# A change to a kernel

A Trainium2 kernel in raw Bass. Each change is traced through the code before it is run; then its result is given, and at the end why.

## The inputs

From the reference program:

~~~python
kernel_name = 'mk_gnn_preln_d4_gnn_r32_7aa908'
~~~

The reference program's inputs, by name, type and shape:

~~~text
x: float32 [1024, 128]
src: int32 [16384]
dst: int32 [16384]
edge_weight: float32 [16384]
L0_gnn_Wm1: float32 [256, 256]
L0_gnn_bm1: float32 [256]
L0_gnn_Wm2: float32 [256, 256]
L0_gnn_bm2: float32 [256]
L0_gnn_Wn1: float32 [512, 512]
L0_gnn_bn1: float32 [512]
L0_gnn_Wn2: float32 [512, 128]
L0_gnn_bn2: float32 [128]
L1_gnn_W0: float32 [128, 128]
L1_gnn_a_src0: float32 [4, 32]
L1_gnn_a_dst0: float32 [4, 32]
L1_gnn_b0: float32 [128]
L1_gnn_W1: float32 [128, 128]
L1_gnn_a_src1: float32 [4, 32]
L1_gnn_a_dst1: float32 [4, 32]
L1_gnn_b1: float32 [128]
L1_gnn_W2: float32 [128, 128]
L1_gnn_a_src2: float32 [4, 32]
L1_gnn_a_dst2: float32 [4, 32]
L1_gnn_b2: float32 [128]
L1_gnn_ln0_g: float32 [128]
L1_gnn_ln0_b: float32 [128]
L1_gnn_ln1_g: float32 [128]
L1_gnn_ln1_b: float32 [128]
L2_gnn_W: float32 [128, 128]
L2_gnn_b: float32 [128]
L3_gnn_W1: float32 [128, 128]
L3_gnn_b1: float32 [128]
L3_gnn_W2: float32 [128, 128]
L3_gnn_b2: float32 [128]
~~~

## The kernel

This version passes the check below. Parts that the changes do not touch are left out, as marked.

~~~python
from contextlib import ExitStack
import concourse.bass as bass
from concourse import mybir
from concourse.alu_op_type import AluOpType as ALU
P = 128
N, E, D = 1024, 16384, 128
NB = N // P
T = E // P
F2 = 2 * D
PAIR = 2 * P
NPAIR = E // PAIR + NB
NCH = 2 * NPAIR
NASK = NPAIR + 2
RAMPED = (1, 3, 5)
SHARED = ("ln1", "ln4", "ln5")
SOON = 8
HEADS, C = 4, 32
CAP = 10
LN_EPS = 1e-5
SLOPE = 0.2
FRAC = 1.0 / 1024.0
FAR = -1e30
BANK = 512
fp32, bf16, fp16 = mybir.dt.float32, mybir.dt.bfloat16, mybir.dt.float16
i32, u32, i16, u8 = mybir.dt.int32, mybir.dt.uint32, mybir.dt.int16, mybir.dt.uint8
ACT = mybir.ActivationFunctionType
AX = mybir.AxisListType
class Chain:
    def __init__(self, eng, sem):
        self.eng, self.sem, self.count, self.base = eng, sem, 0, 0
    def __call__(self, ins):
        ins.then_inc(self.sem, 1)
        self.count += 1
        self.eng.wait_ge(self.sem, self.base + self.count)
def gnn_kernel(nc, I, out):
    ctx = ExitStack()
    with ctx:
        sems = {}
        def S(name):
            if name not in sems:
                sems[name] = ctx.enter_context(nc.semaphore(name))
            return sems[name]
        def sb(name, shape, dt=fp32):
            return ctx.enter_context(nc.sbuf_tensor(name, shape, dt))
        PS = ctx.enter_context(nc.psum_tensor("PS", [P, 8 * BANK], fp32))
        def bank(k, n=1):
            return PS[:, k * BANK:(k + n) * BANK]
# ... lines 48 to 51 left out
        before = sb("before", [P, P])
        beforeb = sb("beforeb", [P, P], bf16)
        notbefb = sb("notbefb", [P, P], bf16)
        ones = sb("ones", [P, P])
        onesb = sb("onesb", [P, P], bf16)
        x = sb("x", [P, NB, D])
        srci = sb("srci", [P, T], i32)
        dsti = sb("dsti", [P, T], i32)
        carried = sb("carried", [P, 2, T])
        key, ew = carried[:, 0, :], carried[:, 1, :]
        Wm1 = sb("Wm1", [P, 2, F2])
        Wm2 = sb("Wm2", [P, 2, F2])
        bm1 = sb("bm1", [P, F2])
        bm2 = sb("bm2", [P, F2])
        h = sb("h", [P, NB, D + 1])
        hn = sb("hn", [P, NB, D])
# ... lines 68 to 78 left out
        BT = sb("BT", [P, NB, N])
        bflat = BT[:].rearrange("p b n -> p (b n)")
        PQ = bflat[:, NB * N // 2:NB * N].rearrange("p (b t f) -> p b t f", b=NB, t=2)
# ... lines 82 to 84 left out
        H = sb("H", [P, NB, T])
# ... lines 86 to 97 left out
        RING = 4
        m2s = sb("m2s", [P, 2, F2])
        OHlo = m2s[:].rearrange("p k f -> p (k f)").rearrange("p (r n) -> p r n", r=RING)
        KV = sb("KV", [P, RING, 2, NCH])
# ... lines 102 to 115 left out
        FEW = 32
        rngf = sb("rngf", [FEW, 2, NPAIR])
        rngi = sb("rngi", [FEW, NPAIR], i32)
        nfrom = sb("nfrom", [FEW, NPAIR])
        falling = sb("falling", [P, NB])
# ... lines 121 to 123 left out
        MS = sb("MS", [P, 2, F2])
# ... lines 125 to 134 left out
        CT = sb("CT", [P, NB, N], i16)
        sqj = sb("sqj", [P, D])
        cntf = sb("cntf", [P, N])
        zeros = hn[:].rearrange("p b f -> p (b f)").bitcast(bf16)
        SKT = sb("SKT", [P, NB, N], bf16)
        SLOTS = 4
        G = bflat[:, NB * N * 3 // 4:NB * N].rearrange("p (s k f) -> p s k f", s=SLOTS, k=2)
        srow = bflat[:, 0:NB * N * 3 // 4].bitcast(u8)[:, 0:NCH * P]
        Pp = SKT[:].rearrange("p b n -> p (b n)")[:, 0:NB * 3 * F2].rearrange("p (b j f) -> p b j f", b=NB, j=3)
        OHsT = KV[:].rearrange("p r k c -> p (r k c)").bitcast(bf16)[:, 0:SLOTS * PAIR]\
            .rearrange("p (s e) -> p s e", s=SLOTS)
        pid1 = sb("pid1", [P, 1])
        srcT = sb("srcT", [P, 2, P], u8)
        pblk = sb("pblk", [FEW, 2, NPAIR])
        pblki = sb("pblki", [FEW, 1], i32)
        Stab = nc.dram_tensor("Stab", [NCH, P], u8, kind="Internal").ap()
        Qtab = nc.dram_tensor("Qtab", [N, F2], fp32, kind="Internal").ap()
        Wtab = nc.dram_tensor("Wtab", [N, N], fp32, kind="Internal").ap()
# ... lines 153 to 157 left out
        SK = n1T[:].rearrange("p m n -> p (m n)").bitcast(bf16).rearrange("p (b n) -> p b n", b=NB)
# ... lines 159 to 163 left out
        EXT = D + 2 * HEADS
# ... lines 165 to 172 left out
        HX = sb("HX", [P, NB, HEADS, C + 1])
        AL = sb("AL", [P, NB, 2 * HEADS])
# ... lines 175 to 188 left out
        TT = [H[:].rearrange("p b t -> p (b t)"), cs[:].rearrange("p b t -> p (b t)")]
        EC = [Wn1[:, 2 * i:2 * i + 2, :].rearrange("p k n -> p (k n)") for i in range(2)] + [cntf[:], hnT[:]]
        drow = [msum[:, 0, :], msum[:, 1, :], TT[0], TT[1]]
        LNC = BT
        tile = lambda hd, j: bank(2 * (j % 2) if hd < HEADS - 1 else (0, 4, 2)[j % 3], 2)
        Apart = lambda k: Apad[:, :, 0:4 * P].rearrange("p u (i c) -> p u i c", c=P)[:, :, :, k]
        Awide = Apad[:].rearrange("p u c -> p (u c)")
        ramped = lambda n: n // NB % HEADS < HEADS - 1 and n % NB in RAMPED
        ramps = [sum(ramped(i) for i in range(n + 1)) for n in range(3 * HEADS * NB)]
        maxes = [n + 1 - ramps[n] for n in range(3 * HEADS * NB)]
        halved = lambda t: t.rearrange("p (u i) -> p u i", u=2)
        junk = [OHd[:, i, 0:N] for i in range(2)]
        OT = KV[:].rearrange("p r k c -> p (r k c)")[0:C + 1, 0:N]
        Y = hn
# ... lines 203 to 206 left out
        HP = msum[:].rearrange("p i n -> p (i n)").bitcast(bf16)[:, 0:3 * NB * (D + 1)]\
# ... lines 208 to 212 left out
        def last_pair(eng, b):
            return eng.value_load(tabs[0:1, NB + b:NB + b + 1], min_val=1, max_val=NPAIR - 1)
        block = ctx.enter_context(nc.Block())
        @block.sync
        def _(eng):
# ... lines 218 to 225 left out
            for l in range(3):
                eng.dma_start(Wg[:, l, :], I[f"L1_gnn_W{l}"]).then_inc(S("wg_loaded"), 16)
                for i, a in enumerate(("src", "dst")):
                    eng.dma_start(acol[:, l, i:i + 1], I[f"L1_gnn_a_{a}{l}"].rearrange("h (c o) -> (h c) o", o=1))\
                       .then_inc(S("wg_loaded"), 16)
# ... lines 231 to 275 left out
        def _(eng):
# ... lines 277 to 285 left out
            g.tensor_scalar(identb[:], iota[:, 0:P], pid[:], None, ALU.is_equal)
            g.tensor_scalar(beforeb[:], iota[:, 0:P], pid[:], None, ALU.is_gt)
            g.tensor_scalar(notbefb[:], iota[:, 0:P], pid[:], None, ALU.is_le)
            g.memset(onesb[:], 1.0)
            g.tensor_scalar(pid1[:], pid[:], 1.0, None, ALU.add)
            g.memset(zb[:], 0.0)
# ... lines 292 to 308 left out
            def parts(to, value):
                split(g.tensor_copy(to[0:32], value[0:32]))
                for rows, less in ((slice(32, 64), 1), (slice(64, 128), 2)):
                    for again in range(less):
                        split(g.tensor_copy(to[rows], value[rows]))
                        split(g.tensor_tensor(value[rows], value[rows], to[rows], ALU.subtract))
                    split(g.tensor_copy(to[rows], value[rows]))
# ... lines 316 to 337 left out
            def gather(p):
                if p >= SLOTS:
                    eng.wait_ge(S("msg_ready"), p - SLOTS + 1)
                for k in range(2):
                    g.indirect_dma_start(
                        out=G[:, p % SLOTS, k, :], out_offset=None, in_=Qtab,
                        in_offset=bass.IndirectOffsetOnAxis(ap=gidx[:, p, k:k + 1], axis=0),
                    ).then_inc(S(f"slot{p % SLOTS}_landed"), 16)
            def turned(p):
                if p == 0:
                    eng.wait_ge(S("sources_soon"), 16)
                if p == SOON:
                    eng.wait_ge(S("sources_later"), 16)
                if p >= SLOTS:
                    eng.wait_ge(S("msg_ready"), p - SLOTS + 1)
                    eng.wait_ge(S("turned_onehots"), p - SLOTS + 1)
                g.tensor_scalar(OHsT[:, p % SLOTS, :], srow[:, min(p, NPAIR - 1) * PAIR:][:, 0:PAIR], pid1[:], None, ALU.is_equal)\
                    .then_inc(S("turned_onehots"), 1)
            def landed(p):
                eng.wait_ge(S(f"slot{p % SLOTS}_landed"), 32 * (p // SLOTS + 1))
                g.sem_inc(S("gathered"), 1)
            gather(0)
# ... lines 360 to 402 left out
        def _(eng):
            a = nc.scalar
            def layernorm(k):
                eng.wait_ge(S("ln_var"), int(k[2:]))
                a.activation(sd[:], ve[:], ACT.Sqrt).then_inc(S("ln_sd"), 1)
                if k in ("ln1", "ln2", "ln3"):
                    a.activation(warm[:], warm[:], ACT.Exp)
                if k in SHARED:
                    eng.wait_ge(S("ln_shifts"), SHARED.index(k) + 1)
                    for b in range(NB // 2, NB):
                        a.activation(h[:, b, 0:D], x[:, b, :], ACT.Relu, scale=rstd[:, b:b + 1], bias=rt[:, b:b + 1])\
                            .then_inc(S("ln_high"), 1)
# ... lines 415 to 442 left out
            def P_part(j):
                eng.wait_ge(S("P_rest"), j)
                a.activation(Pp[:, :, j, :], PQ[:, :, 0, :], ACT.Copy).then_inc(S("P_parts"), 1)
# ... lines 446 to 467 left out
            def scaled_onehots(g):
                for k in range(2):
                    for j in range(3):
                        a.activation(OHe[:, k, j, :], OHs[:, k, :], ACT.Copy, scale=sew[:, j, bass.ds(2 * g + k, 1)])
                eng.wait_ge(S("pair_done"), g + 1)
                a.activation(OHs32[:], OHs[:], ACT.Copy).then_inc(S("scaled_ready"), 1)
            g0, end = 0, last_pair(eng, 0)
            for b in range(NB):
                with eng.Fori(g0, end) as g:
                    eng.wait_ge(S("src_onehots"), g + 1)
                    eng.wait_ge(S("counts_added"), g + 1)
                    scaled_onehots(g)
                    eng.wait_ge(S("m2_biased"), g + 1)
# ... lines 481 to 487 left out
                a.activation(TT[b % 2], bank(2, 2), ACT.Copy).then_inc(S("weights_out"), 1)
                a.activation(msum[:, :, b * P:(b + 1) * P], bank(4)[:, 0:F2].rearrange("p (f n) -> p f n", f=2),
                             ACT.Copy)\
                    .then_inc(S("msum_out"), 1)
                g0, end = end, after
            for b in range(NB):
                eng.wait_ge(S("SKT_done"), b + 1)
# ... lines 495 to 512 left out
            def transposed(k, banks=0, **affine):
                for half in range(2):
                    eng.wait_ge(S(f"{k}_Tp"), half + 1)
                    a.activation(hT[:, half * BANK:(half + 1) * BANK], bank(banks + half),
                                 ACT.Relu if affine else ACT.Copy, **affine).then_inc(S(f"{k}_hT"), 1)
            layernorm("ln1")
            transposed("ln1", 6)
            for l in range(3):
                def distance_out(hd):
                    for half in range(2):
                        eng.wait_ge(S("drow_done"), 2 * (HEADS * l + hd) + half + 1)
                        a.activation(drow[hd][:, half * BANK:(half + 1) * BANK], bank(6 + half), ACT.Copy,
                                     scale=SLOPE - 1.0).then_inc(S("drow_out"), 1)
                distance_out(0)
                for i, nb in enumerate((3, 3, 2)):
                    eng.wait_ge(S("gat_ext_done"), 3 * l + i + 1)
                    ext = bank(i)[:, 0:nb * EXT].rearrange("p (b c) -> p b c", c=EXT)
# ... lines 530 to 534 left out
                def sums_out(hd):
                    eng.wait_ge(S("gat_pv"), HEADS * NB * l + NB * (hd + 1))
                    if l or hd:
                        eng.wait_ge(S("sumsT"), HEADS * l + hd)
                    for half in range(2 if hd < HEADS - 1 else 1):
                        a.activation(OT[:, half * BANK:(half + 1) * BANK],
                                     bank(6 + hd % 2)[half * P // 2:half * P // 2 + C + 1, :], ACT.Copy)\
                            .then_inc(S("sums"), 1)
                def ramp(hd, j):
                    n = HEADS * NB * l + NB * hd + j
                    if not ramped(n):
                        return
                    if n >= 2:
                        eng.wait_ge(S("gat_ec"), n - 1)
                    a.activation(tile(hd, j), drow[hd], ACT.Relu, bias=n8[:, j, hd:hd + 1]).then_inc(S("gat_ramp"), 1)
                eng.wait_ge(S("cols_ready"), l + 1)
                eng.wait_ge(S("banks_clear"), l + 1)
                for hd in range(HEADS):
# ... lines 553 to 556 left out
                    for j in range(NB):
# ... lines 558 to 564 left out
                        a.activation(EC[n % 4], tile(hd, j), ACT.Exp, bias=shift[:, j, hd:hd + 1])\
                            .then_inc(S("gat_ec"), 1)
                        if hd and j == 0:
                            sums_out(hd - 1)
                sums_out(HEADS - 1)
# ... lines 570 to 589 left out
            def entered(half):
                eng.wait_ge(S("wsum_done"), half + 1)
                a.activation(hT[:, half * BANK:(half + 1) * BANK], bank(4 + half), ACT.Copy).then_inc(S("ln5_hT"), 1)
            def hidden(half):
                eng.wait_ge(S("z_done"), half + 1)
                a.activation(zT[:, half * BANK:(half + 1) * BANK], bank(6 + half), ACT.Relu, bias=b31[:])\
                    .then_inc(S("z_ready"), 1)
# ... lines 597 to 600 left out
        def _(eng):
            v = nc.vector
            link = Chain(eng, S("vector_chain"))
            def link_all(send):
                for b in range(NB):
                    last = send(b)
                link(last)
            def layernorm(k, src, dst, relu=True):
# ... lines 609 to 620 left out
                for b in range(NB // 2 if relu else NB):
                    last = v.tensor_scalar(dst[:, b, 0:D], src[:, b, :], bmv[:, b, 0:1], rstd[:, b:b + 1],
                                           ALU.subtract, ALU.mult)
                    if not relu:
                        last.then_inc(S(f"{k}_h"), 1)
                    elif b % 2:
# ... lines 627 to 714 left out
            for k in range(2):
                last = v.tensor_scalar(OHs[:, k, :], iotaN[:, 0:P], srcl[:, k:k + 1], None, ALU.is_equal)
            last.then_inc(S("src_onehots"), 1)
            for k in range(2):
                v.tensor_scalar(OHd[:, k, 0:N], iotaN[:], dstf[:, k:k + 1], None, ALU.is_equal)
# ... lines 720 to 728 left out
            held = bank(6, 2)[0:FEW, :].rearrange("p (u n) -> p u n", u=2)[:, :, 0:NB // 2 * NPAIR]\
                .rearrange("p u (b g) -> p u b g", g=NPAIR)
            for i, rank_of in enumerate((falling[0:FEW, :], iota[0:FEW, 1:NB + 1])):
                last = v.scalar_tensor_tensor(flags.rearrange("p (u b) g -> p u b g", u=2), held, 1.0,
                                              rank_of.unsqueeze(2).to_broadcast([FEW, NB, NPAIR])
# ... lines 734 to 736 left out
                    eng.wait_ge(S("blocks_read"), 1)
                else:
                    link(last)
                link(v.tensor_reduce(rngf[:, i, :], flags.rearrange("p b g -> p g b"), AX.X, ALU.max))
            eng.wait_ge(S("gathered"), 1)
            eng.wait_ge(S("pparts_done"), 1)
            v.tensor_tensor(MS[:], made, G[:, 0, :, :], ALU.add).then_inc(S("msg_ready"), 1)
            link(v.tensor_scalar(rngf[:, 1, :], rngf[:, 1, :], 1.0, -1.0, ALU.max, ALU.add))
            link(v.tensor_scalar(rngf[:, 0, :], rngf[:, 0, :], -1.0, float(NB), ALU.mult, ALU.add))
            link(v.tensor_tensor(rngf[:, 0, :], rngf[:, 0, :], rngf[:, 1, :], ALU.min))
            link(v.tensor_tensor(rngf[:, 1, :], rngf[:, 1, :], rngf[:, 0, :], ALU.subtract))
            link(v.tensor_scalar(rngf[:, 1, :], rngf[:, 1, :], 2.0, None, ALU.add))
            link(v.tensor_copy(rngi[:], rngf[:, 1, :]))
            link(v.tensor_scalar(rngi[:], rngi[:], 1, None, ALU.arith_shift_right))
            link(v.tensor_copy(rngf[:, 1, :], rngi[:]))
            link(v.tensor_scalar(nfrom[:], rngf[:, 1, :], -2.0, float(NB), ALU.mult, ALU.add))
            link(v.tensor_tensor(nfrom[:], nfrom[:], rngf[:, 0, :], ALU.min))
            link(v.tensor_scalar(rngf[:, 1, :], rngf[:, 1, :], 2.0, -1.0, ALU.mult, ALU.add))
            link(v.tensor_tensor(rngf[:, 1, :], rngf[:, 1, :], nfrom[:], ALU.add))
            eng.wait_ge(S("pair_blocks"), 1)
            link(v.tensor_tensor(rngf[:, 1, :], rngf[:, 1, :], pblk[:, 1, :], ALU.add))
            v.scalar_tensor_tensor(rngi[:], nfrom[:], float(NB), rngf[:, 1, :], ALU.mult, ALU.add)\
                .then_inc(S("spans"), 1)
            rankb = bank(4)[:, F2:2 * F2]
            def message(g):
                slot = g & (SLOTS - 1)
                eng.wait_ge(S("gathered"), g + 1)
                eng.wait_ge(S("t_done"), g)
                eng.wait_ge(S("pparts_done"), g + 1)
                v.tensor_tensor(MS[:].rearrange("p k f -> p (k f)"), bank(5),
                                G[:, bass.ds(slot, 1), :, :].rearrange("p o k f -> p (o k f)"),
                                ALU.add).then_inc(S("msg_ready"), 1)
            eng.wait_ge(S("gathered"), 2)
            eng.wait_ge(S("t_done"), 1)
            eng.wait_ge(S("pparts_done"), 2)
            v.tensor_tensor(MS[:], made, G[:, 1, :, :], ALU.add).then_inc(S("msg_ready"), 1)
            g0, end = 0, last_pair(eng, 0)
            for b in range(NB):
                with eng.Fori(g0, end) as g:
                    eng.wait_ge(S("ranks_restarted"), b + 1)
                    eng.wait_ge(S("ranks_done"), g + 1)
                    for k in range(2):
                        last = v.tensor_tensor_reduce(prod[:, k, :], OHs[:, k, :], rankb[:, k * P:(k + 1) * P],
                                                      -FRAC, 1.0 + CAP * FRAC, ALU.mult, ALU.add, rank[:, k:k + 1])
                    last.then_inc(S("ranks_read"), 1)
                    eng.wait_ge(S("ranks_read"), g + 1)
                    v.tensor_scalar(keepv[:], rank[:], 1.0, 1.0 + FRAC, ALU.max, ALU.min).then_inc(S("keep_ready"), 1)
                    eng.wait_ge(S("keep_ready"), g + 1)
                    for k in range(2):
                        last = v.tensor_scalar(OHc[:, k, :], OHs[:, k, :], keepv[:, k:k + 1], None, ALU.mult)
                    last.then_inc(S("counts_ready"), 1)
                    eng.wait_ge(S("m2_done"), g + 1)
                    v.tensor_tensor(m2s[:], bank(7).rearrange("p (k f) -> p k f", k=2),
                                    bm2[:].unsqueeze(1).to_broadcast([P, 2, F2]), ALU.add)\
                        .then_inc(S("m2_biased"), 1)
                    message(g + 2)
                    eng.wait_ge(S("ranks_added"), g + 1)
                    eng.wait_ge(S("scaled_ready"), g + 1)
                    eng.wait_ge(S("counts_ready"), g + 1)
                    for k in range(2):
                        last = v.tensor_scalar(OHs[:, k, :], iotaN[:, 0:P], srcl[:, bass.ds(2 * g + 2 + k, 1)], None,
                                               ALU.is_equal)
                    last.then_inc(S("src_onehots"), 1)
                    eng.wait_ge(S("counts_added"), g + 2)
                    for k in range(2):
                        v.tensor_scalar(OHd[:, k, 0:N], iotaN[:], dstf[:, bass.ds(2 * g + 2 + k, 1)], None, ALU.is_equal)
                after = last_pair(eng, b + 1) if b + 1 < NB else None
                eng.wait_ge(S("ranks_done"), end + 1)
                v.tensor_copy(cntf[:], bank(0, 2)).then_inc(S("counts_out"), 1)
                eng.wait_ge(S("counts_out"), b + 1)
                v.tensor_copy(CT[:, b, :], cntf[:]).then_inc(S("ct_out"), 1)
                eng.wait_ge(S("ct_out"), b + 1)
                v.tensor_tensor(SK[:, b, :], cntf[:], CT[:, b, :], ALU.subtract).then_inc(S("kept_out"), 1)
                eng.wait_ge(S("kept_out"), b + 1)
                g0, end = end, after
            v.sem_inc(S("msg_ready"), NB)
            link(v.reciprocal(rden[:], Ur[:, :, D]))
            link(v.tensor_scalar(rden[:], rden[:], -1.0, None, ALU.mult))
            eng.wait_ge(S("SKT_done"), 1)
            for b in range(NB):
                v.scalar_tensor_tensor(hn[:, b, :], Ur[:, b, 0:D], rden[:, b:b + 1], h[:, b, 0:D], ALU.mult, ALU.add)\
                    .then_inc(S("u_final"), 1)
            link_all(lambda b: v.tensor_tensor(CT[:, b, b * P:(b + 1) * P], CT[:, b, b * P:(b + 1) * P], ident[:],
                                               ALU.add))
            v.tensor_copy(rank[:], rden[:, 0:2]).then_inc(S("loops_added"), 1)
            every = lambda ap: ap.unsqueeze(1).to_broadcast([P, NB, D])
            nodes = lambda k: bank(k, 2).rearrange("p (b f) -> p b f", f=D)
            eng.wait_ge(S("spilled0"), 16 * NB // 2)
            eng.wait_ge(S("spilled1"), 16 * NB // 2)
            for b in range(NB + 1):
                if b == 0:
                    eng.wait_ge(S("gathers_over"), 1)
                    eng.wait_ge(S("turned_onehots"), NASK)
                if b < NB:
                    v.tensor_scalar(LNC[:, b, :], CT[:, b, :], 1.0, None, ALU.max).then_inc(S("lnc_counts"), 1)
                    if b >= 2:
                        eng.wait_ge(S("lnc_ready"), b - 1)
                    v.tensor_scalar(TT[b % 2], CT[:, b, :], 0.5, FAR, ALU.is_lt, ALU.mult).then_inc(S("lnc_shut"), 1)
                if b:
                    eng.wait_ge(S("lnc_shut"), b)
                    eng.wait_ge(S("lnc_logs"), b)
                    v.tensor_tensor(LNC[:, b - 1, :], LNC[:, b - 1, :], TT[(b - 1) % 2], ALU.add)\
                        .then_inc(S("lnc_ready"), 1)
            eng.wait_ge(S("n2_done"), 1)
            link(v.tensor_tensor(Ur[:, :, 0:D], nodes(0), every(bn2[:]), ALU.add))
            link(v.scalar_tensor_tensor(x[:], Ur[:, :, 0:D], 0.0, x[:], ALU.max, ALU.add))
            layernorm("ln1", x, h)
            eng.wait_ge(S("mask_ready"), NB)
            eng.wait_ge(S("lnc_ready"), NB)
            for l in range(3):
                def greatest(hd, i):
                    n = HEADS * NB * l + NB * hd + i
                    if i == 0:
                        eng.wait_ge(S("gat_rowS_done"), HEADS * l + hd + 1)
                    if n >= 2:
                        eng.wait_ge(S("gat_smax"), n - 1)
                    v.tensor_tensor_reduce(junk[n % 2], bank(4, 2), mask[:, i, :], 1.0, 2 * FAR,
                                           ALU.subtract, ALU.max, Sx[:, i, hd:hd + 1]).then_inc(S("gat_smax"), 1)
                def sloped(hd, j):
                    n = HEADS * NB * l + NB * hd + j
                    if j == 0:
                        eng.wait_ge(S("drow_out"), 2 * (HEADS * l + hd + 1))
                        eng.wait_ge(S("banks_clear"), l + 1)
                    if n >= 2:
                        eng.wait_ge(S("gat_ec"), n - 1 if hd < HEADS - 1 or j == 0 else n - 2)
                    v.scalar_tensor_tensor(tile(hd, j), drow[hd], s8[:, j, hd:hd + 1], LNC[:, j, :],
                                           ALU.max, ALU.add).then_inc(S("gat_tt"), 1)
                def divide(hd):
                    eng.wait_ge(S("sumsT"), HEADS * l + hd + 1)
                    o = bank(6 + hd % 2)[:, 0:NB * (C + 1)].rearrange("p (b c) -> p b c", c=C + 1)
                    link(v.reciprocal(rden[:], o[:, :, C]))
                    v.tensor_tensor(Y[:, :, hd * C:(hd + 1) * C], o[:, :, 0:C],
                                    rden[:].unsqueeze(2).to_broadcast([P, NB, C]), ALU.mult)\
                        .then_inc(S("head_divided"), 1)
                    eng.wait_ge(S("head_divided"), HEADS * l + hd + 1)
# ... lines 872 to 879 left out
                for hd in range(HEADS):
                    for j in range(NB):
                        if not ramped(HEADS * NB * l + NB * hd + j):
                            sloped(hd, j)
                        if hd + 1 < HEADS:
                            for i in between.get(j, ()):
                                greatest(hd + 1, i)
                        if hd and j == 3:
                            divide(hd - 1)
                eng.wait_ge(S("gat_pv"), HEADS * NB * (l + 1))
# ... lines 890 to 892 left out
                if l < 2:
                    layernorm(f"ln{l + 2}", Y, h, relu=False)
            link(v.tensor_tensor(x[:], x[:], Y[:], ALU.add))
            layernorm("ln4", x, h)
# ... lines 897 to 909 left out
            def renewed(b):
                eng.wait_ge(S("y2_done"), b // (NB // 2) + 1)
                return v.scalar_tensor_tensor(x[:, b, :], PS[:, 2 * BANK + b * P:2 * BANK + (b + 1) * P],
                                              rden[:, b:b + 1], x[:, b, :], ALU.mult, ALU.add)
# ... lines 914 to 922 left out
        def _(eng):
            t = nc.tensor
            def steady(k, count):
                for _ in range(count):
                    t.matmul(bank(k), onesb[:], zb[:], start=True, stop=True)
            def transpose_nodes(src, banks):
                for b in range(NB):
                    last = t.transpose(PS[:, banks * BANK + b * P:banks * BANK + (b + 1) * P], src[:, b, 0:D], ident[:])
                return last
# ... lines 932 to 943 left out
            for b in range(NB):
                if b >= 2:
                    eng.wait_ge(S("PQ_ready"), b - 1)
                to = bank(2 + b % 2)
                t.matmul(to[:, 0:F2], hT[:, b * P:(b + 1) * P], Wm1[:, 0, :], start=True, stop=True)
                t.matmul(to[:, F2:2 * F2], hT[:, b * P:(b + 1) * P], Wm1[:, 1, :], start=True, stop=False)
                t.matmul(to[:, F2:2 * F2], ones[0:1, :], bm1[0:1, :], start=False, stop=True).then_inc(S("PQ_done"), 1)
            def similar(b):
                other = N // 2 * (1 - b // (NB // 2))
                if b >= 2:
                    eng.wait_ge(S("esim_ready"), b - 1)
                t.matmul(bank(2 + b % 2), hnT[:, b * P:(b + 1) * P], hnT[:, other:other + N // 2],
                         start=True, stop=True).then_inc(S("sim_done"), 1)
            def matched(b):
                if b >= 2:
                    eng.wait_ge(S("u_ready"), b - 1)
                others = range(NB // 2, NB) if b < NB // 2 else range(NB // 2)
                for i, m in enumerate(others):
                    col = b % (NB // 2) * P
                    last = t.matmul(bank(b % 2)[:, 0:D + 1], Esim[:, m, col:col + P], h[:, m, :],
                                    start=(i == 0), stop=(i == NB // 2 - 1))
                last.then_inc(S("u_done"), 1)
            for i in range(T):
                eng.wait_ge(S("sort_onehots"), i + 1)
                t.matmul(bank(5)[:, 0:2 * NCH], OHlo[:, i % RING, :], KV[:, i % RING, :, :].rearrange("p k c -> p (k c)"),
                         start=(i == 0), stop=(i == T - 1)).then_inc(S("sort_free"), 1)
                if i == 24:
                    eng.wait_ge(S("hn_ready"), NB)
                    transpose_nodes(hn, 0).then_inc(S("hn_Tp"), 1)
                if i == 32:
                    eng.wait_ge(S("hnT_ready"), 1)
                    eng.wait_ge(S("PQ_ready"), NB)
                if 34 <= i < 66 and i % 4 == 2:
                    similar((i - 34) // 4)
                if i == 67:
                    eng.wait_ge(S("esim_ready"), NB)
                if 68 <= i < 108 and (i - 68) % 5 == 0:
                    matched((i - 68) // 5)
                if i == 110:
                    eng.wait_ge(S("wg_loaded"), 16 * 17)
                    for l in range(4):
                        last = t.transpose(bank(4)[:, l * D:(l + 1) * D], Wg[:, l, :], ident[:])
                    last.then_inc(S("WgT_done"), 1)
                if i == 114:
                    eng.wait_ge(S("WgT_ready"), 1)
                    eng.wait_ge(S("Acols_ready"), 1)
                    for l in range(3):
                        last = t.matmul(bank(4)[:, l * 2 * HEADS:(l + 1) * 2 * HEADS], WgT[:, l, :], Acols[:, l, :],
                                        start=True, stop=True)
                    last.then_inc(S("Wa_done"), 1)
            eng.wait_ge(S("u_ready"), NB)
            eng.wait_ge(S("Wx_ready"), 2)
            eng.wait_ge(S("zeros_ready"), 1)
            eng.wait_ge(S("sort_read"), 1)
            eng.wait_ge(S("sources_ready"), 1)
            t.matmul(bank(7), zeros[:, 0:P], zeros[:, 0:BANK], start=True, stop=True)
            t.transpose(bank(7)[:, 0:P], srcl[:, 0:P], ident[:])
            t.transpose(bank(7)[0:NCH - P, P:2 * P], srcl[:, P:NCH], ident[:]).then_inc(S("sources_turned"), 1)
            for k in range(5):
                t.matmul(bank(k), zeros[:, 0:P], zeros[:, 0:BANK], start=True, stop=True)
            def transposes():
                for k in range(2):
                    for f in range(2):
                        last = t.transpose(bank(6)[:, (2 * f + k) * P:(2 * f + k + 1) * P],
                                           MS[:, k, f * P:(f + 1) * P], ident[:])
                last.then_inc(S("t_done"), 1)
            def second_layer(k):
                to = bank(7)[:, k * F2:(k + 1) * F2]
                t.matmul(to, m1T[:, k, :], Wm2[:, 0, :], start=True, stop=False)
                return t.matmul(to, m1T[:, 2 + k, :], Wm2[:, 1, :], start=False, stop=True)
            def ranks(pairs):
                for region, tri, k in pairs:
                    last = t.matmul(bank(4)[:, F2 + region * P:F2 + (region + 1) * P], tri[:], OHs[:, k, :],
                                    start=False, stop=False, skip_group_check=True)
                return last
            def sources(slot, blk):
                for k in range(2):
                    for j in range(3):
                        last = t.matmul(bank(5)[:, k * F2:(k + 1) * F2],
                                        OHsT[:, slot, k * P:(k + 1) * P], Pp[:, blk, j, :],
                                        start=(j == 0), stop=(j == 2))
                last.then_inc(S("pparts_done"), 1)
            eng.wait_ge(S("sources_across"), 1)
            eng.wait_ge(S("blocks_marked"), 1)
            for u in range(2):
                marks = inblk[:, u * NB // 2:(u + 1) * NB // 2, :].rearrange("p b (g k) -> p b g k", k=2)
                for k in range(2):
                    last = t.matmul(bank(6 + u)[0:FEW, 0:NB // 2 * NPAIR], onesb[:, 0:FEW], marks[:, :, :, k],
                                    start=(k == 0), stop=(k == 1))
            last.then_inc(S("blocks_counted"), 1)
            t.sem_inc(S("pair_done"), 1)
            t.sem_inc(S("ranks_done"), 1)
            t.sem_inc(S("counts_added"), 1)
            eng.wait_ge(S("blocks_read"), 1)
            eng.wait_ge(S("P_parts"), 3)
            eng.wait_ge(S("turned_onehots"), 1)
            sources(0, 0)
            eng.wait_ge(S("pair_blocks"), 1)
            second = eng.value_load(pblki[0:1, 0:1], min_val=0, max_val=NB - 1)
            eng.wait_ge(S("msg_ready"), 1)
            transposes()
            eng.wait_ge(S("turned_onehots"), 2)
            sources(1, second)
            def layers(g):
                eng.wait_ge(S("m1_ready"), g + 1)
                eng.wait_ge(S("msg_ready"), g + 2)
                transposes()
                second_layer(0)
                second_layer(1).then_inc(S("m2_done"), 1)
            layers(0)
            g0, end = 0, last_pair(eng, 0)
            for b in range(NB):
                eng.wait_ge(S("src_onehots"), g0 + 1)
                ranks(((0, beforeb, 0), (1, onesb, 0), (1, beforeb, 1))).then_inc(S("ranks_restarted"), 1)
                with eng.Fori(g0, end) as g:
                    eng.wait_ge(S("ranks_read"), g + 1)
                    ranks(((0, notbefb, 0), (0, onesb, 1), (1, notbefb, 1))).then_inc(S("ranks_added"), 1)
                    eng.wait_ge(S("spans"), 1)
                    span = eng.value_load(rngi[0:1, bass.ds(g, 1)], min_val=1, max_val=NB * NB * NB - 1)
                    eng.wait_ge(S("turned_onehots"), g + 3)
                    sources((g + 2) & (SLOTS - 1), (span >> 6) & (NB - 1))
                    eng.wait_ge(S("scaled_ready"), g + 1)
                    eng.wait_ge(S("counts_ready"), g + 1)
                    with eng.Fori((span >> 3) & 7, (span & 7) + 1, 2) as d:
                        for k in range(2):
                            for i in range(2):
                                at = d * P + i * P
                                dst = OHd[:, k, bass.ds(at, P)]
                                t.matmul(PS[:, bass.ds(at, P)], OHc[:, k, :], dst,
                                         start=False, stop=False, skip_group_check=True)
                                for j in range(3):
                                    t.matmul(PS[:, bass.ds(at + 2 * BANK, P)], OHe[:, k, j, :], dst,
                                             start=False, stop=False, skip_group_check=True)
                    eng.wait_ge(S("m2_ready"), g + 1)
                    for f in range(2):
                        for k in range(2):
                            last = t.matmul(bank(4)[:, f * P:(f + 1) * P], m2s[:, k, f * P:(f + 1) * P],
                                            OHs32[:, k, :],
                                            start=False, stop=False, skip_group_check=True)
                            if f == 0 and k == 0:
                                last.then_inc(S("counts_added"), 1)
                    last.then_inc(S("pair_done"), 1)
                    eng.wait_ge(S("src_onehots"), g + 2)
                    ranks(((0, beforeb, 0), (1, onesb, 0), (1, beforeb, 1))).then_inc(S("ranks_done"), 1)
                    layers(g + 1)
                after = last_pair(eng, b + 1) if b + 1 < NB else None
                eng.wait_ge(S("counts_out"), b + 1)
                eng.wait_ge(S("msum_out"), b + 1)
                for k in range(5):
                    t.matmul(bank(k), zeros[:, 0:P], zeros[:, 0:BANK], start=True, stop=True)
                g0, end = end, after
            eng.wait_ge(S("kept_out"), NB)
            for b in range(NB):
                if b >= 2:
                    eng.wait_ge(S("SKT_ready"), b - 1)
                for j in range(NB):
                    last = t.transpose(bank(6 + b % 2).bitcast(bf16)[:, j * P:(j + 1) * P],
                                       SK[:, b, j * P:(j + 1) * P], identb[:])
                last.then_inc(S("SKT_done"), 1)
            eng.wait_ge(S("u_final"), NB)
            transpose_nodes(hn, 4).then_inc(S("catT_done"), 1)
            eng.wait_ge(S("wn_loaded"), 16 * 7)
            eng.wait_ge(S("catT_ready"), 1)
            eng.wait_ge(S("SKT_ready"), NB)
            eng.wait_ge(S("m1_ready"), 1)
            for i in range(8):
                m, half = divmod(i, 2)
                if i >= 2:
                    eng.wait_ge(S("n1_ready"), i - 1)
                for c in range(4):
                    src = hT[:] if c == 0 else catT[c - 1]
                    last = t.matmul(bank(6 + i % 2), Wn1[:, c, m * P:(m + 1) * P], src[:, half * BANK:(half + 1) * BANK],
                                    start=(c == 0), stop=(c == 3))
                last.then_inc(S("n1_done"), 1)
            eng.wait_ge(S("n1_ready"), 8)
            for b in range(NB):
                for m in range(4):
                    last = t.matmul(PS[:, b * P:(b + 1) * P], n1T[:, m, b * P:(b + 1) * P], Wn2[:, m, :],
                                    start=(m == 0), stop=(m == 3))
            last.then_inc(S("n2_done"), 1)
            eng.wait_ge(S("loops_added"), 1)
            for i in range(NB):
                if i >= 2:
                    eng.wait_ge(S("mask_ready"), i - 1)
                for j in range(NB):
                    last = t.transpose(bank(2 + i % 2).bitcast(bf16)[:, j * P:(j + 1) * P],
                                       CT[:, j, i * P:(i + 1) * P].bitcast(bf16), identb[:])
                last.then_inc(S("maskT_done"), 1)
            eng.wait_ge(S("bias_parts"), 1)
            steady(4, 14)
            eng.wait_ge(S("ln_sd"), 1)
            steady(4, 12)
            for b in range(NB):
                if b < NB // 2:
                    eng.wait_ge(S("ln_low"), b // 2 + 1)
                else:
                    eng.wait_ge(S("ln_high"), b - NB // 2 + 1)
                last = t.transpose(PS[:, 6 * BANK + b * P:6 * BANK + (b + 1) * P], h[:, b, 0:D], ident[:])
                if b % (NB // 2) == NB // 2 - 1:
                    last.then_inc(S("ln1_Tp"), 1)
            steady(0, 2)
            eng.wait_ge(S("mask_ready"), NB)
            eng.wait_ge(S("Wx_ready"), 2)
            for l in range(3):
                if l:
# ... lines 1149 to 1157 left out
                def source_row(hd):
                    for half in range(2):
                        if hd == 0:
                            eng.wait_ge(S(f"ln{l + 1}_hT"), half + 1)
                        last = t.matmul(bank(4 + half), Wx[:, l, D + hd:D + hd + 1].to_broadcast([P, P]),
                                        hT[:, half * BANK:(half + 1) * BANK], start=True, stop=True)
                    last.then_inc(S("gat_rowS_done"), 1)
                def distance_row(hd):
                    for half in range(2):
                        if hd:
                            eng.wait_ge(S("drow_out"), 2 * (HEADS * l + hd) - 1 + half)
                        t.matmul(bank(6 + half), Wx[:, l, D + HEADS + hd:D + HEADS + hd + 1].to_broadcast([P, P]),
                                 hT[:, half * BANK:(half + 1) * BANK], start=True, stop=True).then_inc(S("drow_done"), 1)
                def bound_row(hd):
                    eng.wait_ge(S("row_parts"), HEADS * l + hd + 1)
                    if hd >= 2:
                        eng.wait_ge(S("head_divided"), HEADS * l + hd - 1)
                    for i in range(4):
                        for u in range(2):
                            at = u * 4 * P + i * P
                            last = t.matmul(bank(6 + hd % 2)[:, i * P:(i + 1) * P], Awide[:, at:at + P], identb[:],
                                            start=(i == 0 and u == 0), stop=(i == 3 and u == 1), skip_group_check=True)
                    last.then_inc(S("rowT_done"), 1)
                    eng.wait_ge(S("rowA_out"), HEADS * l + hd + 1)
                def bounded(hd, j):
                    n = HEADS * NB * l + NB * hd + j
                    if ramped(n):
                        eng.wait_ge(S("gat_ramp"), ramps[n])
                        for half in range(2):
                            t.matmul(tile(hd, j)[:, half * BANK:(half + 1) * BANK], ident[:],
                                     LNC[:, j, half * BANK:(half + 1) * BANK],
                                     start=False, stop=False, skip_group_check=True)
                    else:
                        eng.wait_ge(S("gat_tt"), maxes[n])
                    for half in range(2):
                        last = t.matmul(tile(hd, j)[:, half * BANK:(half + 1) * BANK], sel[:, half, :], rowA[:, hd % 2, :],
                                        start=False, stop=False, skip_group_check=True)
                    last.then_inc(S("gat_rowed"), 1)
                def summed(hd, j):
                    n = HEADS * NB * l + NB * hd + j
                    eng.wait_ge(S("gat_ec"), n + 1)
                    for half in range(2):
                        last = t.matmul(bank(6 + hd % 2)[half * P // 2:half * P // 2 + C + 1, :], HX[:, j, hd, :],
                                        EC[n % 4][:, half * BANK:(half + 1) * BANK],
                                        start=(j == 0), stop=(j == NB - 1))
                    last.then_inc(S("gat_pv"), 1)
                def sums_transposed(hd):
                    eng.wait_ge(S("sums"), 2 * (HEADS * l + hd + 1))
                    for i in range(NB):
                        last = t.transpose(bank(6 + hd % 2)[:, i * (C + 1):(i + 1) * (C + 1)], OT[:, i * P:(i + 1) * P],
                                           ident[0:C + 1, 0:C + 1])
                    last.then_inc(S("sumsT"), 1)
                source_row(0)
                distance_row(0)
                if l == 0:
                    eng.wait_ge(S("bias_parts"), 1)
                for i, nb in enumerate((3, 3, 2)):
                    to = bank(i)[:, 0:nb * EXT].rearrange("p (b c) -> p b c", c=EXT)
                    for b in range(nb):
                        at = (3 * i + b) * P
                        t.matmul(to[:, b, :], hT[:, at:at + P], Wx[:, l, :], start=(b == 0), stop=True,
                                 skip_group_check=True)
                    t.matmul(to[:, :, 0:D], sel3[:], bgp[:, l:l + 1, :].to_broadcast([P, nb, D]),
                             start=False, stop=True, skip_group_check=True).then_inc(S("gat_ext_done"), 1)
                distance_row(1)
                eng.wait_ge(S("gat_ext"), 3 * l + 3)
                for k in range(4):
                    last = t.matmul(bank(k), onesb[:], zb[:], start=True, stop=True)
                last.then_inc(S("banks_clear"), 1)
                distance_row(2)
# ... lines 1228 to 1231 left out
                for hd in range(HEADS):
                    bound_row(hd)
                    for j in range(NB):
                        bounded(hd, j)
                        if hd or j:
                            summed(*divmod(NB * hd + j - 1, NB))
                        if j == 2 and hd:
                            sums_transposed(hd - 1)
                        if j == 5 and hd + 2 < HEADS:
                            eng.wait_ge(S("gat_smax"), HEADS * NB * l + NB * (hd + 2))
                            source_row(hd + 2)
                summed(HEADS - 1, NB - 1)
                sums_transposed(HEADS - 1)
                if l == 0:
                    for b in range(NB):
                        for j in range(NB):
                            last = t.matmul(bank(4)[:, b:b + 1], SKT[:, j, b * P:(b + 1) * P], onesb[:, 0:1],
                                            start=(b == 0 and j == 0), stop=(j == NB - 1),
                                            skip_group_check=True)
                    last.then_inc(S("neighbours"), 1)
            eng.wait_ge(S("lone_added"), 1)
            steady(0, 18)
            eng.wait_ge(S("ln_sd"), 4)
            steady(0, 15)
            def mean(k, g, half, first=False, last=False):
                for j in range(g * (NB // 2), (g + 1) * (NB // 2)):
                    done = t.matmul(bank(4 + half), HP[:, k, j, 0:D], SKT[:, j, half * BANK:(half + 1) * BANK],
                                    start=(first and j == 0), stop=(last and j == NB - 1))
                return done
            for k in range(3):
                for g in range(2):
# ... lines 1263 to 1266 left out
                    for half in range(2):
                        done = mean(k, g, half, k == 0 and g == 0, k == 2 and g == 1)
                        if k == 2 and g == 1:
                            done.then_inc(S("mean_done"), 1)
            for b in range(NB):
# ... lines 1272 to 1279 left out
            def weighed(half, js):
                for j in js:
                    if j < NB // 2:
                        eng.wait_ge(S("ln_low"), 2 * (NB // 4) + j // 2 + 1)
                    else:
                        eng.wait_ge(S("ln_high"), NB + j - NB // 2 + 1)
                    t.matmul(bank(4 + half), h[:, j, 0:D], BT[:, j, half * BANK:(half + 1) * BANK],
                             start=(j == 0), stop=(j == NB - 1))
            def selves(half):
                for i in range(NB // 2):
                    last = t.matmul(bank(4 + half)[:, i * P:(i + 1) * P], h[:, half * (NB // 2) + i, 0:D], ident[:],
                                    start=False, stop=True, skip_group_check=True)
                last.then_inc(S("wsum_done"), 1)
            def hidden(half):
                eng.wait_ge(S("ln5_hT"), half + 1)
                t.matmul(bank(6 + half), W3[:, 0, :], hT[:, half * BANK:(half + 1) * BANK], start=True, stop=True)\
                    .then_inc(S("z_done"), 1)
            def left(half):
                eng.wait_ge(S("z_ready"), half + 1)
                for b in range(half * (NB // 2), (half + 1) * (NB // 2)):
                    last = t.matmul(PS[:, 2 * BANK + b * P:2 * BANK + (b + 1) * P], zT[:, b * P:(b + 1) * P],
                                    W3[:, 1, :], start=True, stop=True)
                last.then_inc(S("y3_done"), 1)
# ... lines 1303 to 1313 left out
_INS = ["x", "src", "dst", "edge_weight", "L0_gnn_Wm1", "L0_gnn_bm1", "L0_gnn_Wm2", "L0_gnn_bm2", "L0_gnn_Wn1",
# ... lines 1315 to 1318 left out
def kernel(**inputs):
    import numpy as np
    import concourse.bacc as _bacc
    from concourse.bass_utils import run_bass_kernel_spmd
    nc = _bacc.Bacc("TRN2", target_bir_lowering=False, num_devices=1)
    arrays, aps = {}, {}
    for name in _INS:
        a = np.ascontiguousarray(inputs[name])
        arrays[f"in_{name}"] = a
        aps[name] = nc.dram_tensor(f"in_{name}", a.shape, mybir.dt.from_np(a.dtype), kind="ExternalInput").ap()
    out = nc.dram_tensor("out_x", (N, D), fp32, kind="ExternalOutput").ap()
# ... lines 1330 to 1333 left out
~~~

## The check

Each version is built for the chip and then run in the instruction-level simulator with its race detector on. The run must end, and the outputs must be finite and agree with the reference within bounds. A version can fail by a data race, a semaphore race, a deadlock, NaN or inf, wrong values, a read of memory that it has not written, or a refusal by the build. The simulator fills memory that was never written with NaN and refuses most reads of bytes that still belong to an earlier tile.

## Change 1, to the kernel above

~~~diff
--- before.py
+++ after.py
@@ -789,7 +789,6 @@
                     v.tensor_tensor(m2s[:], bank(7).rearrange("p (k f) -> p k f", k=2),
                                     bm2[:].unsqueeze(1).to_broadcast([P, 2, F2]), ALU.add)\
                         .then_inc(S("m2_biased"), 1)
-                    message(g + 2)
                     eng.wait_ge(S("ranks_added"), g + 1)
                     eng.wait_ge(S("scaled_ready"), g + 1)
                     eng.wait_ge(S("counts_ready"), g + 1)
@@ -797,6 +796,7 @@
                         last = v.tensor_scalar(OHs[:, k, :], iotaN[:, 0:P], srcl[:, bass.ds(2 * g + 2 + k, 1)], None,
                                                ALU.is_equal)
                     last.then_inc(S("src_onehots"), 1)
+                    message(g + 2)
                     eng.wait_ge(S("counts_added"), g + 2)
                     for k in range(2):
                         v.tensor_scalar(OHd[:, k, 0:N], iotaN[:], dstf[:, bass.ds(2 * g + 2 + k, 1)], None, ALU.is_equal)
@@ -1011,14 +1011,18 @@
                 to = bank(7)[:, k * F2:(k + 1) * F2]
                 t.matmul(to, m1T[:, k, :], Wm2[:, 0, :], start=True, stop=False)
                 return t.matmul(to, m1T[:, 2 + k, :], Wm2[:, 1, :], start=False, stop=True)
-            def ranks(pairs):
-                for region, tri, k in pairs:
+            def ranks(pairs, anew=False):
+                for i, (region, tri, k) in enumerate(pairs):
                     last = t.matmul(bank(4)[:, F2 + region * P:F2 + (region + 1) * P], tri[:], OHs[:, k, :],
-                                    start=False, stop=False, skip_group_check=True)
+                                    start=anew and i < 2, stop=False, skip_group_check=True)
                 return last
-            def sources(slot, blk):
+            def restarted():
+                ranks(((0, beforeb, 0), (1, onesb, 0), (1, beforeb, 1)), anew=True).then_inc(S("ranks_restarted"), 1)
+            def sources(slot, blk, behind=None):
                 for k in range(2):
                     for j in range(3):
+                        if behind is not None and k == 0 and j == 1:
+                            last.then_inc(behind, 1)
                         last = t.matmul(bank(5)[:, k * F2:(k + 1) * F2],
                                         OHsT[:, slot, k * P:(k + 1) * P], Pp[:, blk, j, :],
                                         start=(j == 0), stop=(j == 2))
@@ -1052,19 +1056,18 @@
                 second_layer(1).then_inc(S("m2_done"), 1)
             layers(0)
             g0, end = 0, last_pair(eng, 0)
-            for b in range(NB):
-                eng.wait_ge(S("src_onehots"), g0 + 1)
-                ranks(((0, beforeb, 0), (1, onesb, 0), (1, beforeb, 1))).then_inc(S("ranks_restarted"), 1)
+            eng.wait_ge(S("src_onehots"), 1)
+            restarted()
+            for b in range(NB):
                 with eng.Fori(g0, end) as g:
+                    eng.wait_ge(S("spans"), 1)
+                    span = eng.value_load(rngi[0:1, bass.ds(g, 1)], min_val=1, max_val=NB * NB * NB - 1)
+                    first, least, past = eng.snap((span >> 6) & (NB - 1)), eng.snap((span >> 3) & 7), eng.snap((span & 7) + 1)
                     eng.wait_ge(S("ranks_read"), g + 1)
                     ranks(((0, notbefb, 0), (0, onesb, 1), (1, notbefb, 1))).then_inc(S("ranks_added"), 1)
-                    eng.wait_ge(S("spans"), 1)
-                    span = eng.value_load(rngi[0:1, bass.ds(g, 1)], min_val=1, max_val=NB * NB * NB - 1)
-                    eng.wait_ge(S("turned_onehots"), g + 3)
-                    sources((g + 2) & (SLOTS - 1), (span >> 6) & (NB - 1))
                     eng.wait_ge(S("scaled_ready"), g + 1)
                     eng.wait_ge(S("counts_ready"), g + 1)
-                    with eng.Fori((span >> 3) & 7, (span & 7) + 1, 2) as d:
+                    with eng.Fori(least, past, 2) as d:
                         for k in range(2):
                             for i in range(2):
                                 at = d * P + i * P
@@ -1074,23 +1077,26 @@
                                 for j in range(3):
                                     t.matmul(PS[:, bass.ds(at + 2 * BANK, P)], OHe[:, k, j, :], dst,
                                              start=False, stop=False, skip_group_check=True)
+                    eng.wait_ge(S("turned_onehots"), g + 3)
+                    sources((g + 2) & (SLOTS - 1), first, S("counts_added"))
                     eng.wait_ge(S("m2_ready"), g + 1)
                     for f in range(2):
                         for k in range(2):
                             last = t.matmul(bank(4)[:, f * P:(f + 1) * P], m2s[:, k, f * P:(f + 1) * P],
                                             OHs32[:, k, :],
                                             start=False, stop=False, skip_group_check=True)
-                            if f == 0 and k == 0:
-                                last.then_inc(S("counts_added"), 1)
                     last.then_inc(S("pair_done"), 1)
                     eng.wait_ge(S("src_onehots"), g + 2)
                     ranks(((0, beforeb, 0), (1, onesb, 0), (1, beforeb, 1))).then_inc(S("ranks_done"), 1)
                     layers(g + 1)
                 after = last_pair(eng, b + 1) if b + 1 < NB else None
-                eng.wait_ge(S("counts_out"), b + 1)
-                eng.wait_ge(S("msum_out"), b + 1)
-                for k in range(5):
-                    t.matmul(bank(k), zeros[:, 0:P], zeros[:, 0:BANK], start=True, stop=True)
+                if b + 1 < NB:
+                    restarted()
+                    eng.wait_ge(S("counts_out"), b + 1)
+                    eng.wait_ge(S("msum_out"), b + 1)
+                    for k in range(4):
+                        t.matmul(bank(k), zeros[:, 0:P], zeros[:, 0:BANK], start=True, stop=True)
+                    t.matmul(bank(4)[:, 0:F2], zeros[:, 0:P], zeros[:, 0:F2], start=True, stop=True)
                 g0, end = end, after
             eng.wait_ge(S("kept_out"), NB)
             for b in range(NB):
~~~

### Trace

1. The hunks in order:
 - Vector loop: `message(g + 2)` moves from after `m2_biased` to after the `src_onehots` increment. It touches MS, bank 5, G, `msg_ready`.
 - `ranks(pairs, anew=False)`: `start=anew and i < 2`, on bank 4, columns 256-383 (region 0) and 384-511 (region 1).
 - New `restarted()`: the three "before" matmuls with `anew=True`, incrementing `ranks_restarted`.
 - `sources(..., behind=None)`: the k=0, j=0 matmul may increment a semaphore, here `counts_added`.
 - First restart hoisted before the block loop. `span` loaded earlier and snapped into `first, least, past`. `sources` placed after the count loop.
 - `counts_added` is removed from the m2s matmul.
 - Block end: guarded by `b + 1 < NB`; `restarted()` before the two out-waits; banks 0-3 zeroed whole, bank 4 only in columns 0-255.

2. Does the moved `message` close a cycle? Trip g=0. Vector waits `ranks_added` 1, `scaled_ready` 1 and `counts_ready` 1, writes OHs, increments `src_onehots` to 2, then `message(2)` waits `gathered` 3, `t_done` 2, `pparts_done` 3. Tensor's `t_done` 2 comes from `layers(0)` before the loop. `pparts_done` reached 2 before the loop, and trip 0's `sources` makes it 3 after waits that Vector satisfies earlier (`counts_ready` 1) and ScalarE satisfies (`scaled_ready` 1). Tensor's `m2_ready` needs `m2_biased`, given before the message. Its `src_onehots` 2 is given before the message, and `layers(1)` needs `msg_ready` 3, the message itself. In a middle trip g=20, the same numbers read `pparts_done` 23, `msg_ready` 23. No cycle appears. Part of ScalarE's loop is left out, so its m1 step is unseen.

3. Is slot p=g+2 turned in time? `turned(p)` waits `msg_ready` p-3, that is g-1 for p=g+2. At trip g `msg_ready` is already g+2 from earlier messages. It closes.

4. Is `counts_added` early? `sources` issues k=0, j=0 into bank 5, and at j=1 executes `last.then_inc(behind, 1)` on that first matmul. The Trainium skill states that matmuls complete in program order, so every count matmul reading OHd is finished when it fires. Vector's `counts_added` g+2 wait before OHd is rewritten therefore still covers OHd. Initially `t.sem_inc(S("counts_added"), 1)` gives 1; trip 0 makes 2. Count is unchanged.

5. Is bank 5 overwritten while Vector reads it? Trip g+1 `sources` comes after `layers(g+1)`, which waits `msg_ready` g+3, the increment on the message that read bank 5. Closed by `eng.wait_ge(S("msg_ready"), g + 2)` inside `layers`. The early `span` load needs rngi: `eng.wait_ge(S("spans"), 1)` stands directly above it.

6. What do the written-bits do in the first `restarted()`? Before it, banks 0-4 were zeroed whole with `start=True`, so all bits of bank 4 are set. The calls are:
 - i=0: `(0, beforeb, 0)`, start=True. Per the Trainium skill's PSUM page, this clears the bits of the whole 2 KiB bank on the quadrants written. M is 128, so all four. Region 0 is written and its bits set.
 - i=1: `(1, onesb, 0)`, start=True. This again clears bank 4 everywhere, region 0's bits included. Region 0's data stays. Region 1 is written and its bits set.
 - i=2: `(1, beforeb, 1)`, start=False. Region 1 has bits set, so it adds.
 Afterwards region 0 holds correct data with clear bits.

7. Who writes region 0 next? Trip 0: `ranks(((0, notbefb, 0), (0, onesb, 1), (1, notbefb, 1)))`, all start=False. The first finds region 0's bits clear and overwrites. Vector's trip 0 read is right, because it came before (`ranks_read`). But the intended sum beforeb+notbefb = all ones, the running total of chunk 0 in every row, becomes only the notbefb part: row m loses chunk 0's edges that precede m. Region 1 is still complete. Every later region 0 rank in block 0 inherits the loss.

8. Could the simulator clear only the columns written, saving this? The passing code answers. `bound_row` starts only at `i == 0 and u == 0`, yet writes four column ranges of bank 6 or 7, earlier filled completely by `distance_row` with start=True. Ranges i=1..3 come out right only if that one start cleared their bits too. `gat_ext` uses `start=(b == 0)` in the same way. So clearing is per bank, and the step 7 loss holds.

9. Does bank 4's other half survive? The restart clears bits of columns 0-255, whose data is zero; the first m2s matmul overwrites zeros, later ones add. At f=0, k=0 the bits become set, k=1 adds. This half is sound.

10. Block end, b=0: `restarted()`, then `t.matmul(bank(4)[:, 0:F2], ..., start=True)`. This start clears all of bank 4's bits a third time, now regions 0 and 1. In the next block's first trip `(0, notbefb, 0)` and `(1, notbefb, 1)` both overwrite. Region 1 loses the whole of chunk 0 and the preceding part of chunk 1. The last block b=7 gets no new restart after it, and `ranks_restarted` reaches 8, enough for Vector's b+1=8.

11. Does a rank error reach the output? `tensor_tensor_reduce(... -FRAC, 1.0 + CAP * FRAC ...)` followed by the clamp to `1.0, 1.0 + FRAC` decides whether an edge is among the first CAP=10. 16384 edges over 1024 nodes is 16 per node on average, so the cut acts on many nodes. Ranks too low keep edges beyond ten; these enter cntf, then CT minus, SK, SKT and the neighbour mean. The values stay finite.

12. Is there a bank hazard? `restarted()` now precedes `eng.wait_ge(S("msum_out"), b + 1)`, while ScalarE copies `bank(4)[:, 0:F2]`. Tensor writes columns 256-511: disjoint bytes, same bank and quadrants, no semaphore between. The skill's warning says a TensorE write against another engine's read collides by bank and quadrant, not address. Likewise Vector may read `rankb` after the early `ranks_restarted` while Tensor zeroes columns 0-255. In time, Vector still has two 1024-wide instructions (CT, SK) after `counts_out`, and Tensor runs `layers(g+1)` before the restart, so actual overlap is schedule-dependent. ScalarE's wait before its copy is left out. Whether the detector counts disjoint columns is not shown by the code.

13. Weighing: the lost running totals of steps 7 and 10 occur on every schedule and give finite, wrong keep decisions. The bank 4 overlap of step 12 would be met earlier, at the first block end, but needs concurrency or bank-level flagging. No deadlock or unwritten read was found. The forecast is wrong values, with a bank conflict as the second possibility.

Verdict before the run: it gives wrong values (chance of passing: 5 in 100).

### Result

The version failed with a data race.

~~~text
PsumBankConflict: PSUM bank conflict (core 0): PE WRITE(PS) and the earlier Activation READ(PS) both use PSUM bank 4, partitions 0-31, and nothing orders them: the earlier instruction is Activation instruction #161 and engine PE is only synchronized with Activation instructions through #159.
Prior Instruction I-1606 : ACT Activation out=[dt.float32@msum_set:[[2048, 128], [1024, 2], [1, 128]]] in=[dt.float32@PS_set+2048:[[4096, 128], [1, 256]], 0, 1, 0] func=ActivationFunctionType.Copy  update:S[msum_out]++1
Current Instruction I-5410 :  PE Matmult out=[dt.float32@PS_set+2304:[[4096, 128], [1, 128]]] in=[dt.bfloat16@OHs_set:[[256, 128], [1, 128]], dt.bfloat16@beforeb_set:[[128, 128], [1, 128]]] start_tensor_calc=True stop_tensor_calc=False tile_size=(128, 128) tile_position=(0, 0) 
~~~

## Trying a fix

Step 12: the PE write at PS_set+2304, `beforeb` into region 0 of bank 4, is block-end `restarted()`; Activation #161 is the `msum_out` copy, while PE is synchronized only through #159. Steps 7 and 10 add the `anew` starts and restart-before-zero order, mended here too.

~~~diff
--- before.py
+++ after.py
@@ -1012,11 +1012,11 @@
                 t.matmul(to, m1T[:, k, :], Wm2[:, 0, :], start=True, stop=False)
                 return t.matmul(to, m1T[:, 2 + k, :], Wm2[:, 1, :], start=False, stop=True)
-            def ranks(pairs, anew=False):
-                for i, (region, tri, k) in enumerate(pairs):
+            def ranks(pairs):
+                for region, tri, k in pairs:
                     last = t.matmul(bank(4)[:, F2 + region * P:F2 + (region + 1) * P], tri[:], OHs[:, k, :],
-                                    start=anew and i < 2, stop=False, skip_group_check=True)
+                                    start=False, stop=False, skip_group_check=True)
                 return last
             def restarted():
-                ranks(((0, beforeb, 0), (1, onesb, 0), (1, beforeb, 1)), anew=True).then_inc(S("ranks_restarted"), 1)
+                ranks(((0, beforeb, 0), (1, onesb, 0), (1, beforeb, 1))).then_inc(S("ranks_restarted"), 1)
             def sources(slot, blk, behind=None):
                 for k in range(2):
@@ -1092,5 +1092,4 @@
                 after = last_pair(eng, b + 1) if b + 1 < NB else None
                 if b + 1 < NB:
-                    restarted()
                     eng.wait_ge(S("counts_out"), b + 1)
                     eng.wait_ge(S("msum_out"), b + 1)
@@ -1098,4 +1097,5 @@
                         t.matmul(bank(k), zeros[:, 0:P], zeros[:, 0:BANK], start=True, stop=True)
                     t.matmul(bank(4)[:, 0:F2], zeros[:, 0:P], zeros[:, 0:F2], start=True, stop=True)
+                    restarted()
                 g0, end = end, after
             eng.wait_ge(S("kept_out"), NB)
~~~

The restart now follows the `msum_out` wait. The narrow zero clears all of bank 4's written-bits, so the first write to each rank region overwrites and later ones add; the initial restart adds to zeroed data. `ranks_restarted` still reaches 8. The last block skips its waits, so reuse of banks 2 to 4 rests on `SKT_ready`, likely incremented by ScalarE in left-out lines. That is the main remaining risk, a small one. Chance of passing: 86 in 100.

The patched version passed the check.

The run confirms the patch: with `restarted()` behind both waits and the narrow zeroing, and every rank matmul back at `start=False`, the check passes. It cures the conflict; it was not run on a chip. The written-bit hunks were not tested alone. It gives up the change's early restart at block ends and its `anew` starts. The forecast's `SKT_ready` order is a guess at left-out lines, marked "likely".

## Why change 1 failed

The deciding rule comes from the message: a PE write and an Activation read in one PSUM bank and quadrant must be ordered, even at different bytes.

Before the change, Tensor waited for `counts_out` and `msum_out` at block end, then zeroed five banks, and only then issued the next block's rank matmuls. The change put those matmuls ahead of both waits, so nothing ordered them after ScalarE's copy out of bank 4.

A chip could be harmed too. The Trainium skill's PSUM page says that a TensorE write against a ScalarE read in one bank and quadrant raises `PSUM_COLLISION`, disjoint columns included, and that colliding reads mostly return wrong data. That needs the two to overlap in time; not run.

The trace in hindsight. Step 12 found this exact pair, and step 13 ranked it second. Step 12's "Whether the detector counts disjoint columns is not shown by the code" left the point open. What misled is step 13's ranking and its forecast of wrong values: step 12 itself cited the rule by bank and quadrant, and the check counts accesses that nothing orders, so an actual overlap in time was not required. Step 13 also put a wrong result, visible only at the end, above a conflict it said came earlier.

Steps 6, 7 and 10 agree with the skill's zero-region rule, but the first run stopped before any value was compared, and no run had the order mended and the starts left in: the wrong values were not run. The patched version removes both causes. It keeps the narrow zeroing, which is harmless once the restart follows it, because both rank regions are then written anew.

No step asked what the last block's dropped `msum_out` wait had protected. The patched version drops it too and passed.

To carry over. When a PSUM write moves above a wait, list every other engine's access to that bank and quadrant which the wait covered. Disjoint columns do not excuse an unordered pair, and it does not have to overlap in time to fail the check.
